# A change to a kernel

A Trainium2 kernel in raw Bass. Each change is traced through the code before it is run; then its result is given, and at the end why.

## The inputs

From the reference program:

~~~python
kernel_name = 'mk_adaln_attn_ffn_d2_seqx_r8_b4e510'
~~~

The reference program's inputs, by name, type and shape:

~~~text
x: float32 [4, 256, 256]
fside_BxSxS_0: float32 [4, 256, 256]
cond_512: float32 [4, 64]
L0_cond_w: float32 [256]
L0_cond_u: float32 [256]
L0_attn_Wq: float32 [256, 256]
L0_attn_bq: float32 [256]
L0_attn_Wk: float32 [256, 256]
L0_attn_bk: float32 [256]
L0_attn_Wv: float32 [256, 256]
L0_attn_bv: float32 [256]
L0_attn_Wo: float32 [256, 256]
L0_attn_bo: float32 [256]
L0_cond2_w: float32 [256]
L0_cond2_u: float32 [256]
L0_ffn_weight: bfloat16 [256, 256]
L1_cond_w: float32 [256]
L1_cond_u: float32 [256]
L1_attn_w_project: float32 [768, 256]
L1_attn_w_out: float32 [256, 256]
L1_cond2_w: float32 [256]
L1_cond2_u: float32 [256]
L1_ffn_wg_router: float32 [32, 256]
L1_ffn_w_gate: float32 [32, 256, 176]
L1_ffn_w_up: float32 [32, 256, 176]
L1_ffn_w_down: float32 [32, 176, 256]
L1_ffn_ws_gate: float32 [256, 352]
L1_ffn_ws_up: float32 [256, 352]
L1_ffn_ws_down: float32 [352, 256]
~~~

## The kernel

This version passes the check below. Parts that the changes do not touch are left out, as marked.

~~~python
from contextlib import ExitStack
import concourse.bass as bass
from concourse import mybir
P = 128
F32 = mybir.dt.float32
F32R = mybir.dt.float32r
BF16 = mybir.dt.bfloat16
I32 = mybir.dt.int32
U32 = mybir.dt.uint32
ACT = mybir.ActivationFunctionType
ALU = mybir.AluOpType
AX = mybir.AxisListType
B, T, C, TD = 4, 256, 256, 64
TOK = B * T
NC = C // P
NT = TOK // P
HEADS, HD = 16, 16
SLOT = 32
HPT = P // SLOT
QUADS = HEADS // HPT
PAIRS = HEADS // 2
RING = 4
LAG = 3
CONDS = 4
HI, LO = 0, 1
PRODUCTS = ((HI, HI), (HI, LO), (LO, HI))
E, TOPK, F, FS = 32, 6, 176, 352
CAP = 2 * (TOK * TOPK // E)
CT = CAP // P
GT = T // P
GROUPS = NT // GT
ROWS = E * CAP
GU = 3 * P
FR = F - P
FH = P // 2
FST = -(-FS // P)
RINGE = 4
LEFT = C
WEIGHTS = C + 1
RW = C + 1 + E
E4M3_MAX = 448.0
V_W, V_U = 0, CONDS * NC
V_BQ, V_BK = 2 * CONDS * NC, 2 * CONDS * NC + NC
V_BO, V_BV = V_BK + NC, V_BK + 2 * NC
V_MASK = V_BV + NC
V_N = V_MASK + 2
def build(nc, A, out):
    ctx = ExitStack()
    with ctx:
        def sb(name, shape, dt=F32):
            return ctx.enter_context(nc.sbuf_tensor(name, shape, dt))
        def ps(name, shape, dt=F32):
            return ctx.enter_context(nc.psum_tensor(name, shape, dt))
        sems = {}
        def sem(name):
            if name not in sems:
                sems[name] = ctx.enter_context(nc.semaphore(name))
            return sems[name]
# ... lines 59 to 78 left out
        last = sb("last", [P, 2, NC])
# ... lines 80 to 88 left out
        S = ps("S", [P, HPT, 512])
        TB = ps("TB", [P, 2, 512])
        PJ = ps("PJ", [P, 512])
        OB = ps("OB", [P, 512])
# ... lines 93 to 100 left out
        x8m = sb("x8m", [P, NC, TOK])
# ... lines 102 to 111 left out
        score = sb("score", [P, NT, E])
        score_sum = sb("score_sum", [P, 2, NT])
        top_w = sb("top_w", [P, NT, 8])
        top_e = sb("top_e", [P, NT, 8], U32)
        top_ef = sb("top_ef", [P, NT, 8])
        w_sum = sb("w_sum", [P, 2, NT])
        mask_b = sb("mask_b", [P, NT, E], BF16)
        place = sb("place", [P, NT, TOPK])
        valid = sb("valid", [P, NT, TOPK])
        slot = sb("slot", [P, 3, NT, TOPK])
        slot_i = sb("slot_i", [P, NT, TOPK], U32)
        left = sb("left", [P, NT])
        mask = sb("mask", [P, NT, E])
        y_weight = sb("y_weight", [P, RINGE, CT])
        y_token = sb("y_token", [P, RINGE, CT], U32)
        sg = sb("sg", [P, 2, 512])
        early = ExitStack()
        def sb_early(name, shape, dt=F32):
            return early.enter_context(nc.sbuf_tensor(name, shape, dt))
# ... lines 131 to 136 left out
        rden = sb_early("rden", [P, 2, NC, T])
        wq = [sb_early(f"wq{l}", [P, NC, C]) for l in range(2)]
        wk = [sb_early(f"wk{l}", [P, NC, C]) for l in range(2)]
        wv = [sb_early(f"wv{l}", [P, NC, C]) for l in range(2)]
        wo = [sb_early(f"wo{l}", [P, NC, C]) for l in range(2)]
        early.close()
        wgu_s = sb("wgu_s", [P, 2, 2, NC, GU])
        xgT = sb("xgT", [P, 2, 2, NC, CAP])
        hidden_f = sb("hidden_f", [P, 2, 2, CAP])
        x_tok = sb("x_tok", [P, NT, RW])
        def over(t, lo, *shape):
            names = "abcd"[:len(t.shape) - 1]
            flat = t[tuple([slice(None)] * len(t.shape))].rearrange(f"p {' '.join(names)} -> p ({' '.join(names)})")
            n = 1
            for d in shape:
                n *= d
            names = "abcd"[:len(shape)]
            return flat[:, lo:lo + n].rearrange(f"p ({' '.join(names)}) -> p {' '.join(names)}",
                                                **dict(zip(names, shape)))
        w8f = over(c_all, 0, NC, C)
        w8m = over(c_all, NC * C, NC, C)
        chosen = over(prob, 0, NT, TOPK, E)
        base = over(side, 0, NT, C)
        hs = over(probT, 0, FST, 512)
        xg = over(ratio, 0, RINGE, CT, RW)
        wgu = over(ratio, RINGE * CT * RW, RINGE, NC, GU)
        wd = over(x8m, 0, RINGE, 2, C)
        sil = over(ek, 3072, 2, CAP)
        ye_sb = over(sig, 0, 2, CT, C)
        xe_rows = nc.dram_tensor("xe_rows", [ROWS, RW], F32).ap()
        block = ctx.enter_context(nc.Block())
        SPL = T // P
        HALVES = ((0, slice(0, P)), (1, slice(P, 3 * P)))
        def ratios_of(L, b, last):
            n = 1 + 2 * b + L * (2 * B)
            if L == 0:
                return ((1, b, n, 1), (2, 0, n + 1, 0)) if last else ((0, b + 1, n, 1), (1, b, n + 1, 0))
            return ((3, b, n, 1),) if last else ((2, b + 1, n, 1), (3, b, n + 1, 0))
        AT = (dict(key=0, den=1, forward=2, backward=2, refine=3, done=3, bonus=1, num=2, inverse=2),
              dict(key=4, den=5, forward=6, backward=6, refine=7, done=7, bonus=5, num=6, inverse=6))
        RESIDUAL_AT = 2
        SCORING, PLACING = 13, 6
        def settle(eng, who):
            eng.sem_inc(sem(f"settled_{who}"), 1)
        def fast(ap):
            return ap.bitcast(F32R)
        def tok(b):
            return bass.ds(b * T, T)
        @block.sync
        def _(eng):
            eng.dma_start(vec[:, :], A["vec"]).then_inc(sem("vec_in"), 16)
            eng.dma_start(cond[:, :, :], A["cond"].rearrange("(o b) t -> o b t", o=1).broadcast_to([P, B, TD])).then_inc(sem("cond_in"), 16)
            eng.dma_start(x[:, :, :], A["x"]).then_inc(sem("x_in"), 16)
            eng.dma_start(side[:, :, 0:T], A["side"][:, :, 0:T]).then_inc(sem("side_in"), 16)
            eng.dma_start(side[:, :, T:], A["side"][:, :, T:]).then_inc(sem("side_rest_in"), 16)
            eng.dma_start(w8raw[:, :, :], A["w8"]).then_inc(sem("w8_in"), 16)
            eng.dma_start(ident[:, :], A["ident"]).then_inc(sem("const_in"), 16)
            eng.dma_start(ident_b[:, :], A["ident_b"]).then_inc(sem("const_in"), 16)
            eng.dma_start(causal_b[:, :], A["causal"]).then_inc(sem("const_in"), 16)
            for l in range(2):
                for n, w in (("wq", wq), ("wk", wk), ("wv", wv), ("wo", wo)):
                    eng.dma_start(w[l][:, :, :], A[f"{n}{l}"]).then_inc(sem(f"w{l}_in"), 16)
            for n, t in (("w_router", w_router), ("ws_gu", ws_gu), ("ws_d", ws_d), ("tri", tri_b), ("ones", ones_b),
                         ("expert_of", expert_of), ("left", left)):
                eng.dma_start(t[tuple([slice(None)] * len(t.shape))], A[n]).then_inc(sem("moe_in"), 16)
            eng.wait_ge(sem("zeros_made"), 1)
            n = 4
            flat = xe_rows.rearrange("(n p r) c -> n p r c", n=n, p=P)
            for i in range(n):
                eng.dma_start(flat[i], x8m[:, 0:1, 0:RW].broadcast_to([P, ROWS // (n * P), RW]))\
                   .then_inc(sem("slots_zeroed"), 16)
            def load_weights(e, j, first):
                if not first:
                    eng.wait_ge(sem("wgu_low"), e - RINGE + 1)
                eng.dma_start(wgu[:, j, :, :], A["wgu"][bass.ds(e, 1)].rearrange("e p k n -> (e p) k n"))\
                   .then_inc(sem(f"wgu_in{j}"), 16)
                if not first:
                    eng.wait_ge(sem("down_mm"), e - RINGE + 1)
                eng.dma_start(wd[:, j, :, :], A["wd"][bass.ds(e, 1)].rearrange("e p k n -> (e p) k n"))\
                   .then_inc(sem(f"wd_in{j}"), 16)
            def load_rows(e, j, first):
                if not first:
                    eng.wait_ge(sem("y_to"), 2 * (e - RINGE + 1))
                    eng.wait_ge(sem("x_turned"), NC * (e - RINGE + 1))
                eng.dma_start(xg[:, j, :, :], xe_rows[bass.ds(e * CAP, CAP), :].rearrange("(t p) c -> p t c", p=P))\
                   .then_inc(sem(f"xg_in{j}"), 16)
            eng.wait_ge(sem("c3_made"), B)
            for j in range(RINGE):
                load_weights(j, j, True)
            eng.wait_ge(sem("scattered"), 16 * NT * TOPK)
            for j in range(RINGE):
                load_rows(j, j, True)
            for t in range(NT):
                eng.wait_ge(sem("base_made"), t + 1)
                eng.dma_start(out[t * P:(t + 1) * P, :], base[:, t, :]).then_inc(sem("base_stored"), 16)
            with eng.Fori(0, E // RINGE - 1, 1) as g:
                for j in range(RINGE):
                    load_rows((g + 1) * RINGE + j, j, False)
                    load_weights((g + 1) * RINGE + j, j, False)
            eng.wait_ge(sem("added"), 16 * CT * E)
        @block.gpsimd
        def _(eng):
            eng.memset(v_sb[:, :, :, :], 0.0).then_inc(sem("v_zeroed"), 1)
            eng.memset(x8m[:, 0, :], 0.0).then_inc(sem("zeros_made"), 1)
            def bonus(b, n, buf):
                eng.wait_ge(sem("bonus_exp"), n + 1)
                settle(eng, "pool")
                eng.tensor_tensor(eu[:, buf, 1, :, :], eu[:, buf, 0, :, :], side[:, :, tok(b)], ALU.mult)\
                   .then_inc(sem("bonus_made"), 1)
            def numerator(n, buf):
                eng.wait_ge(sem("bonus_made"), n + 1)
                if not (isinstance(n, int) and n == 0):
                    eng.wait_ge(sem("ratio_made"), n)
                eng.wait_ge(sem("backward"), 2 * n + 2)
                settle(eng, "pool")
                eng.tensor_tensor(nd[:, 1, :, :], both[:, 1, :, :], eu[:, buf, 1, :, :], ALU.add)\
                   .then_inc(sem("num_made"), 1)
            def normalise(L, v, j):
# ... lines 255 to 264 left out
            eng.wait_ge(sem("amax_w"), 1)
            eng.partition_all_reduce(gmax[:, 1:2], amax_w[:, :], P, bass.bass_isa.ReduceOp.max)\
               .then_inc(sem("gmax_w"), 1)
            def attention(L):
                for v in range(LAG - 1):
                    normalise(L, v, v)
                def batch(b, last):
                    for j in range(PAIRS):
                        if j < PAIRS - LAG + 1 or not last:
                            normalise(L, b * PAIRS + j + LAG - 1, j + LAG - 1)
                        for r, (i, bb, n, buf) in enumerate(ratios_of(L, b, last)):
                            if j == AT[r]["bonus"]:
                                bonus(bb, n, buf)
                            if j == AT[r]["num"]:
                                numerator(n, buf)
                with eng.Fori(0, B - 1, 1) as b:
                    batch(b, False)
                batch(B - 1, True)
            attention(0)
            eng.wait_ge(sem("amax_x"), B)
            eng.partition_all_reduce(amax_x[:, 1, :], amax_x[:, 0, :], P, bass.bass_isa.ReduceOp.max)\
               .then_inc(sem("gmax_x"), 1)
            for b in range(B):
                eng.wait_ge(sem("y8_made"), b + 1)
                eng.tensor_tensor(x[:, :, tok(b)], x[:, :, tok(b)], y8[:, :, tok(b)], ALU.add).then_inc(sem("x_res_8"), 1)
            attention(1)
            eng.wait_ge(sem("slots_zeroed"), 64)
            for t in range(NT):
                eng.wait_ge(sem("weights_made"), t // GT + 1)
                eng.wait_ge(sem("slots_made"), t // GT + 1)
                eng.wait_ge(sem("x_tok_made"), t + 1)
                for k in range(TOPK):
                    eng.indirect_dma_start(xe_rows, bass.IndirectOffsetOnAxis(slot_i[:, t, k:k + 1], 0),
                                           x_tok[:, t, :], None, bounds_check=ROWS - 1, oob_is_err=False)\
                       .then_inc(sem("scattered"), 16)
            def add(e, j):
                eng.wait_ge(sem("y_out"), e + 1)
                if not (isinstance(e, int) and e == 0):
                    eng.wait_ge(sem("added"), 16 * CT * e)
                settle(eng, "pool")
                for t in range(CT):
                    eng.indirect_dma_start(out, bass.IndirectOffsetOnAxis(y_token[:, j, t:t + 1], 0),
                                           ye_sb[:, j % 2, t, :], None, bounds_check=TOK - 1, oob_is_err=False,
                                           compute_op=ALU.add).then_inc(sem("added"), 16)
            eng.wait_ge(sem("base_stored"), 16 * NT)
            def group(g):
                for j in range(RINGE):
                    add(g * RINGE + j, j)
            group(0)
            with eng.Fori(1, E // RINGE, 1) as g:
                group(g)
        @block.scalar
        def _(eng):
            eng.wait_ge(sem("tf_sum"), 1)
            eng.activation(tf[:, :], tf[:, :], ACT.Sigmoid).then_inc(sem("tf_made"), 1)
            eng.wait_ge(sem("x_in"), 16)
            eng.activation(sig[:, :, :], x[:, :, :], ACT.Sigmoid).then_inc(sem("sig_made"), 1)
            eng.preload_act_table_set("natural_log_exp_and_others")
# ... lines 323 to 328 left out
            def bonus_exp(n, buf):
                eng.wait_ge(sem("bonus_arg"), n + 1)
                eng.activation(eu[:, buf, 0, :, :], eu[:, buf, 1, :, :], ACT.Exp).then_inc(sem("bonus_exp"), 1)
            def inverse(n):
                eng.wait_ge(sem("den_capped"), n + 1)
                eng.activation(rden[:, 1, :, :], rden[:, 0, :, :], ACT.Ln).then_inc(sem("den_ln"), 1)
                eng.wait_ge(sem("den_ln"), n + 1)
                eng.activation(rden[:, 1, :, :], rden[:, 1, :, :], ACT.Exp, scale=-1.0).then_inc(sem("den_inv"), 1)
# ... lines 337 to 350 left out
            def turned_out(L, v, j):
                eng.wait_ge(sem(f"turned_{L}"), v + 1)
                eng.activation(probT[:, j % 2, :, :], TB[:, :, 0:3 * P], ACT.Copy).then_inc(sem(f"turned_out_{L}"), 1)
            def o_out(L, b, c, first):
                eng.wait_ge(sem(f"pv_{L}"), b * PAIRS + 4 * c + 4)
# ... lines 356 to 376 left out
            def sigmoid_x(L, b):
                eng.wait_ge(sem(f"x_res_{L}"), b + 1)
                eng.activation(sig[:, :, tok(b)], x[:, :, tok(b)], ACT.Sigmoid).then_inc(sem(f"sig_{L}"), 1)
            def attention(L):
                k_out(L, 0, True)
                exps(L, 0, 0, True)
                v_out(L, 0)
                for v in range(1, LAG):
                    exps(L, v, v, True)
                def batch(b, first, last):
                    for j in range(PAIRS):
                        if j == PAIRS // NC:
                            o_out(L, b, 0, first)
                        turned_out(L, b * PAIRS + j, j)
                        if j == PAIRS - LAG and not last:
                            k_out(L, b + 1, False)
                        for r, (i, bb, n, buf) in enumerate(ratios_of(L, b, last)):
                            if j == AT[r]["inverse"]:
                                inverse(n)
                        if j < PAIRS - LAG or not last:
                            exps(L, b * PAIRS + j + LAG, j + LAG, first)
                        for r, (i, bb, n, buf) in enumerate(ratios_of(L, b, last)):
                            if j == AT[r]["key"]:
                                bonus_exp(n, buf)
                        if last and j == PAIRS - 2:
                            for done in range(B - 1):
                                sigmoid_x(L, done)
                    o_out(L, b, 1, first)
                    if not last:
                        v_out(L, b + 1)
                batch(0, True, False)
                with eng.Fori(1, B - 1, 1) as b:
                    batch(b, False, False)
                batch(B - 1, False, True)
# ... lines 411 to 415 left out
                   .then_inc(sem("x8_scaled"), 1)
            eng.wait_ge(sem("scale_ab"), 1)
            for b in range(B + 1):
                if b < B:
                    eng.wait_ge(sem("lin8_mm"), b + 1)
                    eng.activation(y8[:, :, tok(b)], S[:, b, :].rearrange("p (c t) -> p c t", c=NC), ACT.Copy,
                                   scale=scale_ab[:, 0:1]).then_inc(sem("y8_made"), 1)
                if b:
# ... lines 424 to 427 left out
            for q in range(GROUPS):
# ... lines 429 to 431 left out
                for t in range(q * GT, (q + 1) * GT):
                    eng.wait_ge(sem("x_tok_mm"), t + 1)
                    eng.activation(x_tok[:, t, 0:C], TB[:, t % 2, 0:C], ACT.Copy).then_inc(sem("x_tok_made"), 1)
            for n in range(TOK // 512 * FST):
                rows = slice(0, min(P, FS - n % FST * P))
                eng.wait_ge(sem("shared_mm"), n + 1)
# ... lines 438 to 440 left out
                if n % FST == FST - 1:
                    for t in range(n // FST * 4, n // FST * 4 + 4):
                        eng.wait_ge(sem("base_mm"), t + 1)
                        eng.activation(base[:, t, :], TB[:, t % 2, 0:C], ACT.Copy).then_inc(sem("base_made"), 1)
            def silu(e, j, first):
                eng.wait_ge(sem("gu_mm"), e + 1)
                if not (first and j < 2):
                    eng.wait_ge(sem("h_made"), 2 * (e - 1))
                eng.activation(sil[:, j % 2, :], S[:, 0, 0:CAP], ACT.Silu).then_inc(sem("silu_made"), 1)
                eng.activation(sg[FH:, j % 2, 0:CAP], S[0:FH, 2, 0:CAP], ACT.Silu).then_inc(sem("silu_made"), 1)
            def rows_high(e, j):
                for k in range(NC):
                    eng.wait_ge(sem("x_turned"), NC * e + k + 1)
                    eng.activation(fast(xgT[:, j % 2, HI, k, :]), TB[:, k, 0:CAP], ACT.Copy).then_inc(sem("x_hi"), 1)
            def y_out(e, j):
                eng.wait_ge(sem("down_mm"), e + 1)
                eng.wait_ge(sem("y_to"), 2 * e + 2)
                if not (isinstance(e, int) and e < 2):
                    eng.wait_ge(sem("added"), 16 * CT * (e - 1))
                for t in range(CT):
                    src = PJ[:, t * C:(t + 1) * C] if t < 2 else OB[:, 0:C]
                    ins = eng.activation(ye_sb[:, j % 2, t, :], src, ACT.Copy, scale=y_weight[:, j, t:t + 1])
                ins.then_inc(sem("y_out"), 1)
            rows_high(0, 0)
            def group(g, first, last):
                for j in range(RINGE):
                    e = g * RINGE + j
                    if not (last and j == RINGE - 1):
                        rows_high(e + 1, j + 1)
                    silu(e, j, first)
                    if not (first and j == 0):
                        y_out(e - 1, (j - 1) % RINGE)
            group(0, True, False)
            with eng.Fori(1, E // RINGE - 1, 1) as g:
                group(g, False, False)
            group(E // RINGE - 1, False, True)
            y_out(E - 1, RINGE - 1)
        @block.tensor
        def _(eng):
            def project(dst, w, n_out):
                for c in range(NC):
                    for k in range(NC):
                        ins = eng.matmul(dst[:, c * T:(c + 1) * T], w[:, k, c * P:(c + 1) * P], cst[:, k, :],
                                         start=k == 0, stop=k == NC - 1)
                ins.then_inc(sem(n_out), 1)
            def q_mm(L, b, first):
# ... lines 487 to 490 left out
                elif L:
                    eng.wait_ge(sem("c_ready_1"), 1)
                else:
                    eng.wait_ge(sem("ratio_made"), 1)
                if not first:
                    eng.wait_ge(sem(f"v_out_{L}"), b)
                    if not (isinstance(b, int) and b == 1):
                        eng.wait_ge(sem(f"x_res_{L}"), b - 1)
                project(PJ, wq[L], f"q_mm_{L}")
            def k_mm(L, b):
                eng.wait_ge(sem(f"q_out_{L}"), b + 1)
                project(PJ, wk[L], f"k_mm_{L}")
# ... lines 503 to 561 left out
            def attention(L):
                q_mm(L, 0, True)
                k_mm(L, 0)
                eng.wait_ge(sem("const_in"), 48)
                if L:
                    eng.wait_ge(sem("y8_made"), B)
                eng.wait_ge(sem(f"k_out_{L}"), 1)
                scores(L, 0, 0, True)
                for t in range(SPL):
                    v_mm(L, 0, t)
                for v in range(1, LAG):
                    scores(L, v, v, v == 1)
                def batch(b, first, last):
                    for j in range(PAIRS):
                        v = b * PAIRS + j
                        turn(L, v, j, first and j == 0)
                        if j == PAIRS - LAG and not last:
                            pv(L, b, v, j, first)
                            k_mm(L, b + 1)
                            eng.wait_ge(sem(f"k_out_{L}"), b + 2)
                        if j < PAIRS - LAG or not last:
                            scores(L, v + LAG, (j + LAG) % PAIRS, False)
                        if j < NC and not first:
                            y_mm(L, b - 1, j, False)
                        if j != PAIRS - LAG or last:
                            pv(L, b, v, j, first)
                        if j == PAIRS - LAG - 1 and not last:
                            q_mm(L, b + 1, False)
                        if j >= PAIRS - SPL and not last:
                            v_mm(L, b + 1, j - PAIRS + SPL)
                    if last:
                        for c in range(NC):
                            y_mm(L, b, c, True)
                batch(0, True, False)
                with eng.Fori(1, B - 1, 1) as b:
                    batch(b, False, False)
                batch(B - 1, False, True)
# ... lines 599 to 651 left out
            def shared_out(h):
                for t in range(4 * h, 4 * h + 4):
                    if t >= 2:
                        eng.wait_ge(sem("base_made"), t - 1)
                    else:
                        eng.wait_ge(sem("x_tok_made"), NT)
                    for k in range(NC):
                        eng.matmul(TB[:, t % 2, k * P:(k + 1) * P], x[:, k, t * P:(t + 1) * P], ident[:, :],
                                   start=k == 0, stop=False, skip_group_check=True)
                    eng.wait_ge(sem("shared_h"), FST * (h + 1))
                    for f in range(FST):
                        rows = min(P, FS - f * P)
                        ins = eng.matmul(TB[:, t % 2, 0:C], hs[0:rows, f, (t - 4 * h) * P:(t - 4 * h + 1) * P],
                                         ws_d[0:rows, f, :], start=False, stop=f == FST - 1, skip_group_check=True)
                    ins.then_inc(sem("base_mm"), 1)
# ... lines 667 to 678 left out
            def turn_rows(e, j, g, first):
                eng.wait_ge(sem(f"xg_in{j % RINGE}"), 16 * (g + 1))
                for k in range(NC):
                    if first:
                        eng.wait_ge(sem("base_made"), NT)
                    else:
                        eng.wait_ge(sem("x_lo"), NC * (e - 1) + k + 1)
                    for t in range(CT):
                        ins = eng.transpose(TB[:, k, t * P:(t + 1) * P], xg[:, j % RINGE, t, k * P:(k + 1) * P],
                                            ident[:, :])
                    ins.then_inc(sem("x_turned"), 1)
            def gate_up(e, j, first):
                eng.wait_ge(sem("wgu_low"), e + 1)
                eng.wait_ge(sem("x_lo"), NC * (e + 1))
                if not first:
                    eng.wait_ge(sem("h_made"), 2 * e)
                else:
                    eng.wait_ge(sem("shared_h"), 2 * FST)
                for m in range(3):
                    n = 0
                    for k in range(NC):
                        for a, b in PRODUCTS:
                            ins = eng.matmul(S[:, m, 0:CAP], fast(wgu_s[:, j % 2, a, k, m * P:(m + 1) * P]),
                                             fast(xgT[:, j % 2, b, k, :]), start=n == 0, stop=n == NC * len(PRODUCTS) - 1)
                            n += 1
                ins.then_inc(sem("gu_mm"), 1)
            def down(e, j, g, first):
                eng.wait_ge(sem(f"wd_in{j}"), 16 * (g + 1))
                eng.wait_ge(sem("h_made"), 2 * e + 2)
                if not first:
                    eng.wait_ge(sem("y_out"), e)
                for t in range(CT):
                    dst = PJ[:, t * C:(t + 1) * C] if t < 2 else OB[:, 0:C]
                    for part in range(2):
                        ins = eng.matmul(dst, hidden_f[:, j % 2, part, t * P:(t + 1) * P], wd[:, j % RINGE, part, :],
                                         start=part == 0, stop=part == 1)
                ins.then_inc(sem("down_mm"), 1)
            turn_rows(0, 0, 0, True)
            def group(g, first, last):
                for j in range(RINGE):
                    e = g * RINGE + j
                    if not (last and j == RINGE - 1):
                        turn_rows(e + 1, j + 1, g + (j + 1) // RINGE, False)
                    gate_up(e, j, first and j == 0)
                    if not (first and j == 0):
                        down(e - 1, (j - 1) % RINGE, g if j else g - 1, first and j == 1)
            group(0, True, False)
            with eng.Fori(1, E // RINGE - 1, 1) as g:
                group(g, False, False)
            group(E // RINGE - 1, False, True)
            down(E - 1, RINGE - 1, E // RINGE - 1, False)
        @block.vector
        def _(eng):
            eng.wait_ge(sem("cond_in"), 16)
            eng.tensor_reduce(tf[:, :], cond[:, :, :], AX.X, ALU.add).then_inc(sem("tf_sum"), 1)
            eng.wait_ge(sem("side_in"), 16)
            eng.wait_ge(sem("vec_in"), 16)
            eng.tensor_scalar(ek[:, 1, :, 0:T], side[:, :, 0:T], 30.0, None, ALU.min).then_inc(sem("k_capped"), 1)
            eng.wait_ge(sem("tf_made"), 1)
            eng.tensor_scalar(half_tf[:, :], tf[:, :], 0.5, 0.5, ALU.mult, ALU.add).then_inc(sem("tf_parts"), 1)
            eng.tensor_scalar(neg_out_tf[:, :], tf[:, :], -0.2, -0.8, ALU.mult, ALU.add).then_inc(sem("tf_parts"), 1)
            eng.wait_ge(sem("dw_made"), 1)
            eng.wait_ge(sem("tf_parts"), 2)
            eng.tensor_tensor(decay[:, :, :], dw[:, :].rearrange("p (n o) -> p n o", o=1).broadcast_to([P, CONDS * NC, B]),
                              half_tf[:, :].rearrange("p (o b) -> p o b", o=1).broadcast_to([P, CONDS * NC, B]), ALU.mult)\
               .then_inc(sem("decay_made"), 1)
            eng.wait_ge(sem("decay_made"), 1)
            eng.tensor_scalar(decay_p[:, :, :], decay[:, :, :], 1.0, None, ALU.add).then_inc(sem("decay_parts"), 1)
            eng.tensor_scalar(decay_m[:, :, :], decay[:, :, :], -1.0, 1.0, ALU.mult, ALU.add).then_inc(sem("decay_parts"), 1)
            eng.wait_ge(sem("decay_parts"), 2)
            eng.tensor_tensor(decay_q[:, :, :], decay_p[:, :, :], decay_m[:, :, :], ALU.mult).then_inc(sem("decay_q"), 1)
            def bonus_arg(i, b, n, buf):
                if not (isinstance(n, int) and n < 2):
                    eng.wait_ge(sem("num_made"), n - 1)
                for c in range(NC):
# ... lines 754 to 791 left out
            def make_ratio(i, b, n):
                eng.wait_ge(sem("newton"), 2 * n + 2)
                eng.wait_ge(sem("num_made"), n + 1)
                eng.tensor_tensor(ratio[:, i, :, tok(b)], rden[:, 0, :, :], nd[:, 1, :, :], ALU.mult)\
                   .then_inc(sem("ratio_made"), 1)
# ... lines 797 to 856 left out
            def totals(L, v, j):
                eng.wait_ge(sem(f"exp_{L}"), v + 1)
                eng.reciprocal(rtotal[:, j % RING, :, :], total[:, j % RING, :, :]).then_inc(sem(f"rtotal_{L}"), 1)
# ... lines 860 to 866 left out
            def quantise(dst, v, m, name, count):
                eng.tensor_scalar(m.bitcast(I32), v.bitcast(I32), 0x7F800000, None, ALU.bitwise_and)\
                   .then_inc(sem(name), 1)
                eng.wait_ge(sem(name), count + 1)
                eng.tensor_scalar(m, m, 2.0 ** -6, 1.5 * 2.0 ** 20, ALU.max, ALU.mult).then_inc(sem(name), 1)
                eng.wait_ge(sem(name), count + 2)
                eng.tensor_tensor(v, v, m, ALU.add).then_inc(sem(name), 1)
                eng.wait_ge(sem(name), count + 3)
                eng.tensor_tensor(dst, v, m, ALU.subtract).then_inc(sem(name + "_done"), 1)
            def scale_of(j, gsem):
                eng.wait_ge(sem(gsem), 1)
                eng.tensor_scalar(scale8[:, j:j + 1], gmax[:, j:j + 1], 1.0 / E4M3_MAX, 1e-12, ALU.mult, ALU.max)\
                   .then_inc(sem("scale8"), 1)
                eng.wait_ge(sem("scale8"), 2 - j)
                eng.reciprocal(inv8[:, j:j + 1], scale8[:, j:j + 1]).then_inc(sem("inv8"), 1)
                eng.wait_ge(sem("inv8"), 2 - j)
# ... lines 883 to 887 left out
            def attention(L):
                q_out(L, 0, True)
                for v in range(LAG):
                    maxima(L, v, v)
                    if v:
                        totals(L, v - 1, v - 1)
                if L == 0:
                    quantise_weight()
                def batch(b, first, last):
                    for j in range(PAIRS):
                        v = b * PAIRS + j
                        if j < PAIRS - LAG or not last:
                            maxima(L, v + LAG, j + LAG)
                        if j < PAIRS - LAG + 1 or not last:
                            totals(L, v + LAG - 1, j + LAG - 1)
                        if j == RESIDUAL_AT and not first:
                            residual(L, b - 1)
                        for r, (i, bb, n, buf) in enumerate(ratios_of(L, b, last)):
                            if j == AT[r]["key"]:
                                bonus_arg(i, bb, n, buf)
                                scan_forward(i, bb, n, 0)
                            if j == AT[r]["den"]:
                                scan_backward(i, bb, n, 0)
                                denominator(n, buf)
                            if j == AT[r]["forward"]:
                                scan_forward(i, bb, n, 1)
                            if j == AT[r]["backward"]:
                                scan_backward(i, bb, n, 1)
                            if j == AT[r]["refine"]:
                                refine(n)
                                if i == 2 * L and not last:
                                    gate(bb, n, *(("sig_made", 1), ("sig_8", bb + 1))[L])
                            if j == AT[r]["done"]:
                                if i == 2 * L and not last:
                                    next_input(L, bb, n, bb + 1 if L == 0 else B + bb)
                                else:
                                    make_ratio(i, bb, n)
                        if j == PAIRS - LAG - 1 and not last:
                            q_out(L, b + 1, False)
                    if last:
                        for done in range(B - 1):
                            condition(L, done)
                        residual(L, b)
                        condition(L, b)
                batch(0, True, False)
                with eng.Fori(1, B - 1, 1) as b:
                    batch(b, False, False)
                batch(B - 1, False, True)
            attention(0)
            eng.wait_ge(sem("gmax_x"), 1)
            eng.tensor_reduce(gmax[:, 0:1], amax_x[:, 1, :], AX.X, ALU.max).then_inc(sem("gmax_all"), 1)
            scale_of(0, "gmax_all")
            eng.tensor_tensor(scale_ab[:, :], scale8[:, 0:1], scale8[:, 1:2], ALU.mult).then_inc(sem("scale_ab"), 1)
            eng.wait_ge(sem("slots_zeroed"), 64)
            for b in range(B):
                eng.wait_ge(sem("x8_scaled"), b + 1)
                quantise(x8[:, :, tok(b)], c_all[:, :, tok(b)], x8m[:, :, tok(b)], "x8q", 3 * b)
            eng.wait_ge(sem("v_mm_0"), B)
            apply(cst[:, :, :], 2, 0, "c_ready_1", "sig_8", 1, 2 * B + 1)
            attention(1)
            lg = PJ[:, 0:NT * E].rearrange("p (t e) -> p t e", t=NT)
            def along(v, n):
                return v.rearrange("p (t o) -> p t o", o=1).broadcast_to([P, GT, n])
            def choose(q):
                tiles, at = range(q * GT, (q + 1) * GT), SCORING * q
# ... lines 953 to 955 left out
                eng.wait_ge(sem("scoring"), at + 1)
                eng.tensor_tensor(logit[:, g, :], lg[:, g, :], along(logit_max[:, g], E), ALU.subtract)\
                   .then_inc(sem("logit_made"), 1)
                eng.wait_ge(sem("score_exp"), q + 1)
                eng.tensor_reduce(score_sum[:, 0, g], score[:, g, :], AX.X, ALU.add).then_inc(sem("scoring"), 1)
                eng.wait_ge(sem("scoring"), at + 2)
                eng.reciprocal(score_sum[:, 1, g], score_sum[:, 0, g]).then_inc(sem("scoring"), 1)
# ... lines 963 to 986 left out
                eng.tensor_copy(mask_b[:, g, :], mask[:, g, :]).then_inc(sem("mask_made"), 1)
                eng.tensor_reduce(w_sum[:, 0, g], top_w[:, g, 0:TOPK], AX.X, ALU.add).then_inc(sem("scoring"), 1)
                eng.wait_ge(sem("scoring"), at + 10)
                eng.tensor_scalar(w_sum[:, 1, g], w_sum[:, 0, g], 1e-20, None, ALU.add).then_inc(sem("scoring"), 1)
                eng.wait_ge(sem("scoring"), at + 11)
                eng.reciprocal(w_sum[:, 0, g], w_sum[:, 1, g]).then_inc(sem("scoring"), 1)
# ... lines 993 to 999 left out
            def place_group(q):
                g, at = slice(q * GT, (q + 1) * GT), PLACING * q
                eng.wait_ge(sem("place_mm"), q + 1)
                for t in range(q * GT, (q + 1) * GT):
                    ins = eng.tensor_tensor(chosen[:, t, :, :], chosen[:, t, :, :],
                                            OB[:, t * E:(t + 1) * E].rearrange("p (o e) -> p o e", o=1)
                                            .broadcast_to([P, TOPK, E]), ALU.mult)
                ins.then_inc(sem("placing"), 1)
                eng.wait_ge(sem("placing"), at + 1)
                eng.tensor_reduce(place[:, g, :], chosen[:, g, :, :], AX.X, ALU.add).then_inc(sem("placing"), 1)
                eng.wait_ge(sem("placing"), at + 2)
                eng.tensor_scalar(valid[:, g, :], place[:, g, :], float(CAP), None, ALU.is_lt).then_inc(sem("placing"), 1)
                eng.wait_ge(sem("placing"), at + 3)
                eng.tensor_tensor(slot[:, 0, g, :], place[:, g, :], valid[:, g, :], ALU.mult).then_inc(sem("placing"), 1)
                eng.tensor_scalar(slot[:, 2, g, :], valid[:, g, :], -float(ROWS), float(ROWS), ALU.mult, ALU.add)\
                   .then_inc(sem("placing"), 1)
                eng.wait_ge(sem("placing"), at + 5)
                eng.scalar_tensor_tensor(slot[:, 1, g, :], top_ef[:, g, 0:TOPK], float(CAP), slot[:, 0, g, :],
                                         ALU.mult, ALU.add).then_inc(sem("placing"), 1)
                eng.wait_ge(sem("placing"), at + PLACING)
                eng.tensor_tensor(slot_i[:, g, :], slot[:, 1, g, :], slot[:, 2, g, :], ALU.add)\
                   .then_inc(sem("slots_made"), 1)
            choose(0)
# ... lines 1023 to 1025 left out
            place_group(GROUPS - 1)
            for n in range(TOK // 512 * FST):
                rows = slice(0, min(P, FS - n % FST * P))
                eng.wait_ge(sem("shared_silu"), n + 1)
                if n >= FST:
                    eng.wait_ge(sem("base_mm"), 4)
                eng.tensor_tensor(hs[rows, n % FST, :], sg[rows, n % 2, :], S[rows, n % 2 * 2 + 1, :], ALU.mult)\
                   .then_inc(sem("shared_h"), 1)
            def weights_split(e, j, g):
                eng.wait_ge(sem(f"wgu_in{j}"), 16 * (g + 1))
                if not (isinstance(e, int) and e < 2):
                    eng.wait_ge(sem("gu_mm"), e - 1)
                eng.tensor_copy(fast(wgu_s[:, j % 2, HI, :, :]), wgu[:, j, :, :]).then_inc(sem("w_hi"), 1)
                eng.wait_ge(sem("w_hi"), e + 1)
                eng.tensor_tensor(fast(wgu_s[:, j % 2, LO, :, :]), wgu[:, j, :, :], wgu_s[:, j % 2, HI, :, :],
                                  ALU.subtract).then_inc(sem("wgu_low"), 1)
            def send_to(e, j, g):
                eng.wait_ge(sem(f"xg_in{j}"), 16 * (g + 1))
                if not (isinstance(e, int) and e < RINGE):
                    eng.wait_ge(sem("added"), 16 * CT * (e - RINGE + 1))
                eng.tensor_scalar(y_token[:, j, :], xg[:, j, :, LEFT], -1.0, float(TOK), ALU.mult, ALU.add)\
                   .then_inc(sem("y_to"), 1)
                eng.tensor_copy(y_weight[:, j, :].rearrange("p (t o) -> p t o", o=1), xg[:, j, :, bass.ds(e + WEIGHTS, 1)])\
                   .then_inc(sem("y_to"), 1)
            def rows_low(e, j):
                for k in range(NC):
                    eng.wait_ge(sem("x_hi"), NC * e + k + 1)
                    eng.tensor_tensor(fast(xgT[:, j % 2, LO, k, :]), TB[:, k, 0:CAP], xgT[:, j % 2, HI, k, :], ALU.subtract)\
                       .then_inc(sem("x_lo"), 1)
            def hidden(e, j):
                if not (isinstance(e, int) and e < 2):
                    eng.wait_ge(sem("down_mm"), e - 1)
                eng.wait_ge(sem("silu_made"), 2 * e + 1)
                eng.tensor_tensor(hidden_f[:, j % 2, 0, :], sil[:, j % 2, :], S[:, 1, 0:CAP], ALU.mult)\
                   .then_inc(sem("h_made"), 1)
                eng.wait_ge(sem("silu_made"), 2 * e + 2)
                eng.tensor_tensor(hidden_f[FH:, j % 2, 1, :], sg[FH:, j % 2, 0:CAP], S[FH:, 2, 0:CAP],
                                  ALU.mult).then_inc(sem("h_made"), 1)
            for j in range(2):
                eng.memset(hidden_f[0:FH, j, 1, :], 0.0).then_inc(sem("h_padded"), 1)
            eng.wait_ge(sem("h_padded"), 2)
            weights_split(0, 0, 0)
            weights_split(1, 1, 0)
            send_to(0, 0, 0)
            rows_low(0, 0)
            def group(g, first, last):
                for j in range(RINGE):
                    e = g * RINGE + j
                    final = last and j == RINGE - 1
                    if not final:
                        rows_low(e + 1, j + 1)
                    hidden(e, j)
                    if not (last and j >= RINGE - 2):
                        weights_split(e + 2, (j + 2) % RINGE, g + (j + 2) // RINGE)
                    if not final:
                        send_to(e + 1, (j + 1) % RINGE, g + (j + 1) // RINGE)
            group(0, True, False)
            with eng.Fori(1, E // RINGE - 1, 1) as g:
                group(g, False, False)
            group(E // RINGE - 1, False, True)
def layout(inputs):
    import numpy as np
    def chunks(w, n=NC):
        return np.ascontiguousarray(w.reshape(n, P, -1).transpose(1, 0, 2))
    f32 = {k: np.asarray(v) for k, v in inputs.items()}
    bf16 = f32["L0_ffn_weight"].dtype
    a = {"x": chunks(f32["x"].reshape(TOK, C).T), "side": chunks(f32["fside_BxSxS_0"].reshape(TOK, C).T),
         "cond": f32["cond_512"]}
    vec = np.zeros((P, V_N), np.float32)
# ... lines 1095 to 1116 left out
    wgu = np.zeros((E, C, GU), np.float32)
# ... lines 1118 to 1128 left out
    a["expert_of"] = np.tile(np.arange(E, dtype=np.float32), (P, 1))
    return a
def kernel(**inputs):
# ... lines 1132 to 1136 left out
    args = {n[3:]: nc.dram_tensor(n, v.shape, mybir.dt.from_np(v.dtype), kind="ExternalInput").ap()
            for n, v in arrays.items()}
    out = nc.dram_tensor("out_0", (TOK, C), F32, kind="ExternalOutput").ap()
# ... lines 1140 to 1143 left out
~~~

## The check

Each version is built for the chip and then run in the instruction-level simulator with its race detector on. The run must end, and the outputs must be finite and agree with the reference within bounds. A version can fail by a data race, a semaphore race, a deadlock, NaN or inf, wrong values, a read of memory that it has not written, or a refusal by the build. The simulator fills memory that was never written with NaN and refuses most reads of bytes that still belong to an earlier tile. The race detector takes semaphore waits and drains, with what follows from them, as order. Queue order serves between TensorE's matmuls and transposes, except in the row-tile case below; on another engine it does not order a compute instruction's write after an earlier compute instruction's read, whatever the distance. It also counts as data races, when nothing orders them, two engines on one PSUM bank and 32-partition quadrant, reads included; two matmuls from different row tiles of one tiling mode into one bank and quadrant; and two Pool instructions in which different Q7 cores both read or both write the same 16 partitions, the cores being counted from each operand's start partition. A wait on an engine's compute instruction covers its earlier compute instructions. Most reads of SBUF or PSUM bytes last written under another tensor's name are refused, padding included.

## Change 1, to the kernel above

~~~diff
--- before.py
+++ after.py
@@ -3,7 +3,6 @@
 from concourse import mybir
 P = 128
 F32 = mybir.dt.float32
-F32R = mybir.dt.float32r
 BF16 = mybir.dt.bfloat16
 I32 = mybir.dt.int32
 U32 = mybir.dt.uint32
@@ -22,8 +21,6 @@
 RING = 4
 LAG = 3
 CONDS = 4
-HI, LO = 0, 1
-PRODUCTS = ((HI, HI), (HI, LO), (LO, HI))
 E, TOPK, F, FS = 32, 6, 176, 352
 CAP = 2 * (TOK * TOPK // E)
 CT = CAP // P
@@ -140,8 +137,7 @@
         wv = [sb_early(f"wv{l}", [P, NC, C]) for l in range(2)]
         wo = [sb_early(f"wo{l}", [P, NC, C]) for l in range(2)]
         early.close()
-        wgu_s = sb("wgu_s", [P, 2, 2, NC, GU])
-        xgT = sb("xgT", [P, 2, 2, NC, CAP])
+        xgT = sb("xgT", [P, 2, NC, CAP])
         hidden_f = sb("hidden_f", [P, 2, 2, CAP])
         x_tok = sb("x_tok", [P, NT, RW])
         def over(t, lo, *shape):
@@ -164,6 +160,7 @@
         sil = over(ek, 3072, 2, CAP)
         ye_sb = over(sig, 0, 2, CT, C)
         xe_rows = nc.dram_tensor("xe_rows", [ROWS, RW], F32).ap()
+        odd_out = nc.dram_tensor("odd_out", [TOK, C], F32).ap()
         block = ctx.enter_context(nc.Block())
         SPL = T // P
         HALVES = ((0, slice(0, P)), (1, slice(P, 3 * P)))
@@ -178,8 +175,6 @@
         SCORING, PLACING = 13, 6
         def settle(eng, who):
             eng.sem_inc(sem(f"settled_{who}"), 1)
-        def fast(ap):
-            return ap.bitcast(F32R)
         def tok(b):
             return bass.ds(b * T, T)
         @block.sync
@@ -205,9 +200,11 @@
             for i in range(n):
                 eng.dma_start(flat[i], x8m[:, 0:1, 0:RW].broadcast_to([P, ROWS // (n * P), RW]))\
                    .then_inc(sem("slots_zeroed"), 16)
+            eng.dma_start(odd_out.rearrange("(p r) c -> p r c", p=P), x8m[:, 0:1, 0:C].broadcast_to([P, NT, C]))\
+               .then_inc(sem("slots_zeroed"), 16)
             def load_weights(e, j, first):
                 if not first:
-                    eng.wait_ge(sem("wgu_low"), e - RINGE + 1)
+                    eng.wait_ge(sem("gu_mm"), e - RINGE + 1)
                 eng.dma_start(wgu[:, j, :, :], A["wgu"][bass.ds(e, 1)].rearrange("e p k n -> (e p) k n"))\
                    .then_inc(sem(f"wgu_in{j}"), 16)
                 if not first:
@@ -233,7 +230,8 @@
                 for j in range(RINGE):
                     load_rows((g + 1) * RINGE + j, j, False)
                     load_weights((g + 1) * RINGE + j, j, False)
-            eng.wait_ge(sem("added"), 16 * CT * E)
+            eng.wait_ge(sem("added_0"), 16 * CT * (E // 2))
+            eng.wait_ge(sem("merged"), 16)
         @block.gpsimd
         def _(eng):
             eng.memset(v_sb[:, :, :, :], 0.0).then_inc(sem("v_zeroed"), 1)
@@ -288,7 +286,7 @@
                 eng.wait_ge(sem("y8_made"), b + 1)
                 eng.tensor_tensor(x[:, :, tok(b)], x[:, :, tok(b)], y8[:, :, tok(b)], ALU.add).then_inc(sem("x_res_8"), 1)
             attention(1)
-            eng.wait_ge(sem("slots_zeroed"), 64)
+            eng.wait_ge(sem("slots_zeroed"), 80)
             for t in range(NT):
                 eng.wait_ge(sem("weights_made"), t // GT + 1)
                 eng.wait_ge(sem("slots_made"), t // GT + 1)
@@ -297,22 +295,26 @@
                     eng.indirect_dma_start(xe_rows, bass.IndirectOffsetOnAxis(slot_i[:, t, k:k + 1], 0),
                                            x_tok[:, t, :], None, bounds_check=ROWS - 1, oob_is_err=False)\
                        .then_inc(sem("scattered"), 16)
-            def add(e, j):
+            def add(e, j, g):
                 eng.wait_ge(sem("y_out"), e + 1)
-                if not (isinstance(e, int) and e == 0):
-                    eng.wait_ge(sem("added"), 16 * CT * e)
+                if not (isinstance(e, int) and e < 2):
+                    eng.wait_ge(sem(f"added_{j % 2}"), 16 * CT * (g * (RINGE // 2) + j // 2))
                 settle(eng, "pool")
                 for t in range(CT):
-                    eng.indirect_dma_start(out, bass.IndirectOffsetOnAxis(y_token[:, j, t:t + 1], 0),
+                    eng.indirect_dma_start((out, odd_out)[j % 2], bass.IndirectOffsetOnAxis(y_token[:, j, t:t + 1], 0),
                                            ye_sb[:, j % 2, t, :], None, bounds_check=TOK - 1, oob_is_err=False,
-                                           compute_op=ALU.add).then_inc(sem("added"), 16)
+                                           compute_op=ALU.add).then_inc(sem(f"added_{j % 2}"), 16)
             eng.wait_ge(sem("base_stored"), 16 * NT)
             def group(g):
                 for j in range(RINGE):
-                    add(g * RINGE + j, j)
+                    add(g * RINGE + j, j, g)
             group(0)
             with eng.Fori(1, E // RINGE, 1) as g:
                 group(g)
+            for j in range(2):
+                eng.wait_ge(sem(f"added_{j}"), 16 * CT * (E // 2))
+            eng.dma_start(out.rearrange("(p r) c -> p (r c)", p=P), odd_out.rearrange("(p r) c -> p (r c)", p=P),
+                          max_dma_last_dim=4096, accum_op=ALU.add).then_inc(sem("merged"), 16)
         @block.scalar
         def _(eng):
             eng.wait_ge(sem("tf_sum"), 1)
@@ -448,33 +450,33 @@
                     eng.wait_ge(sem("h_made"), 2 * (e - 1))
                 eng.activation(sil[:, j % 2, :], S[:, 0, 0:CAP], ACT.Silu).then_inc(sem("silu_made"), 1)
                 eng.activation(sg[FH:, j % 2, 0:CAP], S[0:FH, 2, 0:CAP], ACT.Silu).then_inc(sem("silu_made"), 1)
-            def rows_high(e, j):
+            def rows_out(e, j):
                 for k in range(NC):
                     eng.wait_ge(sem("x_turned"), NC * e + k + 1)
-                    eng.activation(fast(xgT[:, j % 2, HI, k, :]), TB[:, k, 0:CAP], ACT.Copy).then_inc(sem("x_hi"), 1)
-            def y_out(e, j):
+                    eng.activation(xgT[:, j % 2, k, :], TB[:, k, 0:CAP], ACT.Copy).then_inc(sem("x_made"), 1)
+            def y_out(e, j, g):
                 eng.wait_ge(sem("down_mm"), e + 1)
                 eng.wait_ge(sem("y_to"), 2 * e + 2)
                 if not (isinstance(e, int) and e < 2):
-                    eng.wait_ge(sem("added"), 16 * CT * (e - 1))
+                    eng.wait_ge(sem(f"added_{j % 2}"), 16 * CT * (g * (RINGE // 2) + j // 2))
                 for t in range(CT):
                     src = PJ[:, t * C:(t + 1) * C] if t < 2 else OB[:, 0:C]
                     ins = eng.activation(ye_sb[:, j % 2, t, :], src, ACT.Copy, scale=y_weight[:, j, t:t + 1])
                 ins.then_inc(sem("y_out"), 1)
-            rows_high(0, 0)
+            rows_out(0, 0)
             def group(g, first, last):
                 for j in range(RINGE):
                     e = g * RINGE + j
                     if not (last and j == RINGE - 1):
-                        rows_high(e + 1, j + 1)
+                        rows_out(e + 1, j + 1)
                     silu(e, j, first)
                     if not (first and j == 0):
-                        y_out(e - 1, (j - 1) % RINGE)
+                        y_out(e - 1, (j - 1) % RINGE, g if j else g - 1)
             group(0, True, False)
             with eng.Fori(1, E // RINGE - 1, 1) as g:
                 group(g, False, False)
             group(E // RINGE - 1, False, True)
-            y_out(E - 1, RINGE - 1)
+            y_out(E - 1, RINGE - 1, E // RINGE - 1)
         @block.tensor
         def _(eng):
             def project(dst, w, n_out):
@@ -682,25 +684,22 @@
                     if first:
                         eng.wait_ge(sem("base_made"), NT)
                     else:
-                        eng.wait_ge(sem("x_lo"), NC * (e - 1) + k + 1)
+                        eng.wait_ge(sem("x_made"), NC * (e - 1) + k + 1)
                     for t in range(CT):
                         ins = eng.transpose(TB[:, k, t * P:(t + 1) * P], xg[:, j % RINGE, t, k * P:(k + 1) * P],
                                             ident[:, :])
                     ins.then_inc(sem("x_turned"), 1)
-            def gate_up(e, j, first):
-                eng.wait_ge(sem("wgu_low"), e + 1)
-                eng.wait_ge(sem("x_lo"), NC * (e + 1))
+            def gate_up(e, j, g, first):
+                eng.wait_ge(sem(f"wgu_in{j}"), 16 * (g + 1))
+                eng.wait_ge(sem("x_made"), NC * (e + 1))
                 if not first:
                     eng.wait_ge(sem("h_made"), 2 * e)
                 else:
                     eng.wait_ge(sem("shared_h"), 2 * FST)
                 for m in range(3):
-                    n = 0
                     for k in range(NC):
-                        for a, b in PRODUCTS:
-                            ins = eng.matmul(S[:, m, 0:CAP], fast(wgu_s[:, j % 2, a, k, m * P:(m + 1) * P]),
-                                             fast(xgT[:, j % 2, b, k, :]), start=n == 0, stop=n == NC * len(PRODUCTS) - 1)
-                            n += 1
+                        ins = eng.matmul(S[:, m, 0:CAP], wgu[:, j, k, m * P:(m + 1) * P], xgT[:, j % 2, k, :],
+                                         start=k == 0, stop=k == NC - 1)
                 ins.then_inc(sem("gu_mm"), 1)
             def down(e, j, g, first):
                 eng.wait_ge(sem(f"wd_in{j}"), 16 * (g + 1))
@@ -719,7 +718,7 @@
                     e = g * RINGE + j
                     if not (last and j == RINGE - 1):
                         turn_rows(e + 1, j + 1, g + (j + 1) // RINGE, False)
-                    gate_up(e, j, first and j == 0)
+                    gate_up(e, j, g, first and j == 0)
                     if not (first and j == 0):
                         down(e - 1, (j - 1) % RINGE, g if j else g - 1, first and j == 1)
             group(0, True, False)
@@ -938,7 +937,7 @@
             eng.tensor_reduce(gmax[:, 0:1], amax_x[:, 1, :], AX.X, ALU.max).then_inc(sem("gmax_all"), 1)
             scale_of(0, "gmax_all")
             eng.tensor_tensor(scale_ab[:, :], scale8[:, 0:1], scale8[:, 1:2], ALU.mult).then_inc(sem("scale_ab"), 1)
-            eng.wait_ge(sem("slots_zeroed"), 64)
+            eng.wait_ge(sem("slots_zeroed"), 80)
             for b in range(B):
                 eng.wait_ge(sem("x8_scaled"), b + 1)
                 quantise(x8[:, :, tok(b)], c_all[:, :, tok(b)], x8m[:, :, tok(b)], "x8q", 3 * b)
@@ -1031,27 +1030,14 @@
                     eng.wait_ge(sem("base_mm"), 4)
                 eng.tensor_tensor(hs[rows, n % FST, :], sg[rows, n % 2, :], S[rows, n % 2 * 2 + 1, :], ALU.mult)\
                    .then_inc(sem("shared_h"), 1)
-            def weights_split(e, j, g):
-                eng.wait_ge(sem(f"wgu_in{j}"), 16 * (g + 1))
-                if not (isinstance(e, int) and e < 2):
-                    eng.wait_ge(sem("gu_mm"), e - 1)
-                eng.tensor_copy(fast(wgu_s[:, j % 2, HI, :, :]), wgu[:, j, :, :]).then_inc(sem("w_hi"), 1)
-                eng.wait_ge(sem("w_hi"), e + 1)
-                eng.tensor_tensor(fast(wgu_s[:, j % 2, LO, :, :]), wgu[:, j, :, :], wgu_s[:, j % 2, HI, :, :],
-                                  ALU.subtract).then_inc(sem("wgu_low"), 1)
             def send_to(e, j, g):
                 eng.wait_ge(sem(f"xg_in{j}"), 16 * (g + 1))
                 if not (isinstance(e, int) and e < RINGE):
-                    eng.wait_ge(sem("added"), 16 * CT * (e - RINGE + 1))
+                    eng.wait_ge(sem(f"added_{j % 2}"), 16 * CT * ((g - 1) * (RINGE // 2) + j // 2 + 1))
                 eng.tensor_scalar(y_token[:, j, :], xg[:, j, :, LEFT], -1.0, float(TOK), ALU.mult, ALU.add)\
                    .then_inc(sem("y_to"), 1)
                 eng.tensor_copy(y_weight[:, j, :].rearrange("p (t o) -> p t o", o=1), xg[:, j, :, bass.ds(e + WEIGHTS, 1)])\
                    .then_inc(sem("y_to"), 1)
-            def rows_low(e, j):
-                for k in range(NC):
-                    eng.wait_ge(sem("x_hi"), NC * e + k + 1)
-                    eng.tensor_tensor(fast(xgT[:, j % 2, LO, k, :]), TB[:, k, 0:CAP], xgT[:, j % 2, HI, k, :], ALU.subtract)\
-                       .then_inc(sem("x_lo"), 1)
             def hidden(e, j):
                 if not (isinstance(e, int) and e < 2):
                     eng.wait_ge(sem("down_mm"), e - 1)
@@ -1064,19 +1050,12 @@
             for j in range(2):
                 eng.memset(hidden_f[0:FH, j, 1, :], 0.0).then_inc(sem("h_padded"), 1)
             eng.wait_ge(sem("h_padded"), 2)
-            weights_split(0, 0, 0)
-            weights_split(1, 1, 0)
             send_to(0, 0, 0)
-            rows_low(0, 0)
             def group(g, first, last):
                 for j in range(RINGE):
                     e = g * RINGE + j
                     final = last and j == RINGE - 1
-                    if not final:
-                        rows_low(e + 1, j + 1)
                     hidden(e, j)
-                    if not (last and j >= RINGE - 2):
-                        weights_split(e + 2, (j + 2) % RINGE, g + (j + 2) // RINGE)
                     if not final:
                         send_to(e + 1, (j + 1) % RINGE, g + (j + 1) // RINGE)
             group(0, True, False)
~~~

### Trace

1. Hunks in order.
- Constants: `F32R`, `HI, LO`, `PRODUCTS` and, later, `fast` go.
- SBUF: `wgu_s` goes and `xgT` becomes `[P, 2, NC, CAP]`, so `hidden_f` and `x_tok` move down over other early bytes.
- DRAM: `odd_out`, `[TOK, C]`, is new.
- Sync: a fifth DMA counts on `slots_zeroed`; `load_weights` waits on `gu_mm`; the end waits on `added_0` and `merged`.
- Pool: waits for 80; `add` alternates `out`/`odd_out` and `added_0`/`added_1`; a merge DMA follows.
- Scalar: `rows_out` increments `x_made`; `y_out` takes `g`.
- Tensor: `turn_rows` waits on `x_made`; `gate_up` reads `wgu` and `xgT` as plain fp32.
- Vector: wait of 80; `weights_split` and `rows_low` go; `send_to` has a new count.

2. Removed names. Every printed use of `fast`, `HI`, `LO`, `PRODUCTS`, `wgu_s`, `x_lo`, `x_hi`, `wgu_low`, `w_hi` and plain `added` is removed by the diff. Whether an omitted line uses one cannot be seen, and nothing is guessed there.

3. Space. CAP = 2*(1024*6//32) = 384 and CT = 3. Old late bytes: `wgu_s` 12288, `xgT` 12288, `hidden_f` 6144, `x_tok` 8*289*4 = 9248. New: `xgT` 0 to 6144, `hidden_f` to 12288, `x_tok` to 21536. The total falls by 18432 bytes.

4. Does `x_tok` in its lower place overwrite an early tensor still in use? Its columns 0:C are written after `x_tok_mm`, in the routing phase. The printed early tensors are `rden` and the attention weights. `rden` is consumed by `make_ratio` on Vector before routing. The weights are read by TensorE before the last attention output, and routing depends on that output through the residual. Lines 131 to 136 (other early tensors) and 993 to 999 are left out. On the printed lines the reads are over.
`hidden_f` rows 0:FH of part 1 are cleared by `eng.memset(hidden_f[0:FH, j, 1, :], 0.0)`, and the rest is written by `hidden`, so no byte is read under an old name.

5. `odd_out` zeroing. `"(p r) c -> p r c", p=P` gives r = 1024/128 = 8 = NT, matching `broadcast_to([P, NT, C])`. The source `x8m[:, 0:1, 0:C]` was zeroed under `zeros_made`. Five DMAs give 80. Vector waits 80 before `quantise` overwrites `x8m`, and Pool waits 80 before scattering. The count 80 is met only by all five, and all 1024 rows are written before any accumulate.

6. Loads of `wgu`. Is a slot refilled while TensorE reads it? Expert 4 into slot 0 waits `gu_mm` >= 1, set by the last matmul of `gate_up(0)`; expert 31 into slot 3 waits 28, that of expert 27. The Trainium skill's TensorE page says MATMULs complete in program order, so that increment covers the earlier reads. In the other direction, `gate_up` waits `wgu_in{j}` at 16*(g+1): expert 0 at 16, expert 4 at 32, expert 31 at 128. A slot has only one load in flight, so no other increments can meet these.

7. `xgT` and TB. `rows_out(2)` rewrites `xgT[:, 0]`, read by `gate_up(0)`. It waits `x_turned` >= 5. TensorE issues turn 0, turn 1, gate_up 0, turn 2, so the wait on turn 2 covers gate_up 0. For e = 31, turn 31 follows gate_up 29 likewise. `gate_up(e)` waits `x_made` >= 2(e+1), both chunks copied. `turn_rows(1)`, k = 0, overwrites TB bank 0 after `x_made` >= 1, ScalarE's copy of that bank. Vector no longer reads TB, so no wait on Vector is missing.

8. What else went with `x_lo`? It tied TensorE to Vector. S is still guarded: `shared_h` >= 2*FST for the first, `h_made` >= 2e afterwards. `hidden` waits `silu_made`, so ScalarE's reads of S banks 0 and 2 precede that count. `silu` waits `gu_mm`, which follows `shared_h`, so the old reads of `sg` are done.

9. New operands. `wgu[:, j, k, m*P:(m+1)*P]` is 128x128 fp32 stationary and `xgT[:, j % 2, k, :]` is 128x384 fp32 moving. The output is 384 fp32, 1536 bytes of one 2 KiB bank. `start=k == 0` opens each bank's own group. Both operands are fp32 and legal, and the products are no coarser than the split.

10. Parity counts. `add` waits 48*(2g + j//2). e = 2 waits 48 on `added_0` (expert 0); e = 4, g = 1, j = 0, waits 96 (0, 2); e = 7 waits 144 on `added_1` (1, 3, 5); e = 31 waits 48*15 = 720. These are exactly all earlier experts of that parity.
Could a later batch fill a count early? Pool issues a batch only after the previous batch of its parity is complete, so no.
`y_out` uses the same formula with expert and slot adjusted: inside group g at j = 0 it is called with j = 3 and g-1. For e = 3 that is 48 on `added_1`, expert 1, the former user of `ye_sb[:, 1]`. `y_out(31, 3, 7)` waits 720.

11. `send_to`: e = 4 is called from j = 3 of group 0 with j = 0, g = 1, and waits 48*1 on `added_0`, expert 0. e = 31 waits 48*(12+1+1) = 672, the 14 odd experts through 27. That is the last reader of `y_token[:, 3]`; `y_weight` was read by `y_out` before that add.

12. Do the adds of neighbouring experts touch? Even goes to `out`, odd to `odd_out`, with separate `ye_sb[:, j % 2]`. Batches on one tensor are ordered by the wait. Within a batch an expert's rows are distinct tokens, and empty slots give TOK, dropped by `bounds_check=TOK - 1`. The DMA page of the Trainium skill demands a semaphore wait between accumulates to the same bytes; the parity wait supplies it.

13. Merge. Pool waits both semaphores at 48*16 = 768, then accumulates `odd_out` into `out`, both `[128, 2048]` in the same layout. The same DMA page allows accumulate only from GpSimd, which is the issuer here. How the builder reads `max_dma_last_dim=4096` is unknown. Sync waits `merged`, so the run ends after it.

14. Cycles. `load_rows(5)` stands behind `load_weights(4)`, which needs `gu_mm` 1 and `down_mm` 1; TensorE reaches both before turn 5. `load_weights(7)` needs `down_mm` 4, from down(3) after gate_up(4), which needs loads 4 and turn 5 only. `send_to(e+1)` needs add(e-3), whose `y_out` precedes `silu(e-1)` or stands beside it, without needing that `send_to`. No loop forms.

15. Weighing. No printed line yields a fault. The riskiest new access is the merge's read-modify-write of `out`, closed by `eng.wait_ge(sem(f"added_{j}"), 16 * CT * (E // 2))`. Residual doubt lies in the moved `x_tok` over unseen early tensors and in the builder's handling of the DRAM accumulate. The forecast is a pass.

Verdict before the run: it passes the check (chance of passing: 83 in 100).

### Result

The version passed the check. It also gave the right result on a Trainium2 chip.

## Why change 1 passed

A near version failed with a data race:

~~~text
RaceCondition: Single-core race (core 0)
WRITE(x8m) without proper synchronization with prior op READ(x8m) that updates odd_zeroed to 16, but this WRITE only waited on odd_zeroed >= 0. The prior op is SDMA packets on HWDGE queue of SP (qSPDynamicHW) engines 0,1,2,3,4,5,6,7,8,9,10,11,12,13,14,15 (#28 on engine 0).
Prior Instruction I-81 :  SP DMACopy out=[dt.float32@odd_out_set:[[256, 1024], [1, 1], [1, 256]]] in=[dt.float32@x8m_set:[[2048, 128], [0, 8], [1, 256]]] queue=qSPDynamicHW mode=Copy oob_is_err=True cce_op=AluOpType.bypass single_packet=False ant_dge_precooked=False  update:S[odd_zeroed]+=16
[cut]
~~~

From that version to this one:

~~~diff
--- before.py
+++ after.py
@@ -202,5 +202,5 @@
                    .then_inc(sem("slots_zeroed"), 16)
             eng.dma_start(odd_out.rearrange("(p r) c -> p r c", p=P), x8m[:, 0:1, 0:C].broadcast_to([P, NT, C]))\
-               .then_inc(sem("odd_zeroed"), 16)
+               .then_inc(sem("slots_zeroed"), 16)
             def load_weights(e, j, first):
                 if not first:
@@ -287,5 +287,5 @@
                 eng.tensor_tensor(x[:, :, tok(b)], x[:, :, tok(b)], y8[:, :, tok(b)], ALU.add).then_inc(sem("x_res_8"), 1)
             attention(1)
-            eng.wait_ge(sem("slots_zeroed"), 64)
+            eng.wait_ge(sem("slots_zeroed"), 80)
             for t in range(NT):
                 eng.wait_ge(sem("weights_made"), t // GT + 1)
@@ -306,5 +306,4 @@
                                            compute_op=ALU.add).then_inc(sem(f"added_{j % 2}"), 16)
             eng.wait_ge(sem("base_stored"), 16 * NT)
-            eng.wait_ge(sem("odd_zeroed"), 16)
             def group(g):
                 for j in range(RINGE):
@@ -939,5 +938,5 @@
             scale_of(0, "gmax_all")
             eng.tensor_tensor(scale_ab[:, :], scale8[:, 0:1], scale8[:, 1:2], ALU.mult).then_inc(sem("scale_ab"), 1)
-            eng.wait_ge(sem("slots_zeroed"), 64)
+            eng.wait_ge(sem("slots_zeroed"), 80)
             for b in range(B):
                 eng.wait_ge(sem("x8_scaled"), b + 1)
~~~

The easiest place to break is the buffer `x8m`, not `odd_out`. The added DMA takes its zeros from `x8m[:, 0:1, 0:C]`, and Vector later overwrites `x8m`: `quantise(x8[:, :, tok(b)], c_all[:, :, tok(b)], x8m[:, :, tok(b)], ...)` writes its scratch there. That write needs a wait covering the fifth DMA's read.

In this version all five zeroing DMAs count on `slots_zeroed`, 5 * 16 = 80, and Vector runs `eng.wait_ge(sem("slots_zeroed"), 80)` before `quantise`. Only all five completions reach 80.

The near version counted the fifth DMA on `odd_zeroed`. Pool waited for it at 16, which protected the accumulates into `odd_out`, but Vector waited only for `slots_zeroed` at 64. The message names that DMA (I-81, `in=` `x8m_set`) as the unordered prior READ and says the WRITE waited on `odd_zeroed >= 0`. The writing instruction is cut; it is likely the first write of `quantise`.

The rule is the checker's: a compute engine's write after an SP DMA's read needs a wait that covers the read. The Trainium skill's DMA page agrees that only a DMA's full semaphore increment shows its completion.

The new accumulates hold through the parity counts, up to 720 for expert 31, and the merge starts only after both semaphores reach 768.

The trace in hindsight. Step 5 decided it: it saw that the fifth DMA reads `x8m`, and that "Vector waits 80 before `quantise` overwrites `x8m`". The near run shows that this wait is needed. Steps 10 to 13 close the other new risk, the two accumulating streams and their merge.

One step is false. Step 14 says gate_up(4) "needs loads 4 and turn 5 only"; it also waits `x_made` at 10 and `h_made` at 8. Those come from ScalarE's copies and from `hidden(3)`, so no cycle follows.

Step 4 rested partly on left-out early tensors, step 2 on unseen uses of removed names, and step 13 on the builder's handling of `max_dma_last_dim=4096`. The pass settles these for the check, and the chip run gave the right result.

To carry over. When a DMA is added that reads a buffer reused later, check that the buffer's next writer is ordered after that DMA's read, for example by a wait on that DMA's own completion count; a wait by the consumer of the DMA's destination on another engine does not by itself protect the source.
